# A change to a kernel

A Trainium2 kernel in Tile for eight cores. Each change is traced through the code before it is run; then its result is given, and at the end why.

## The inputs

From the reference program:

~~~python
kernel_name = 'mk_vit_tower_d1_tok_img512_a37709'
~~~

The reference program's inputs, by name, type and shape, before any split over the cores:

~~~text
x: bfloat16 [64, 256, 257, 2]
L0_tok_sqrt_eig: bfloat16 [1, 256, 257]
L0_tok_pct: bfloat16 [257, 256, 256]
L0_attn_K: bfloat16 [512, 512]
L0_attn_temperature: bfloat16 [1]
L0_attn_bias: bfloat16 [1]
L0_ffn_W: bfloat16 [7, 160, 160]
L0_ffn_b: bfloat16 [7, 160]
~~~

## The kernel

This version passes the check below.

~~~python
import ml_dtypes
import numpy as np
import concourse.bass as bass
from concourse import mybir
from concourse.libnrt import PhysicalAddress, get_dma_mask_from_physical, logical_to_physical_core_id
BF = mybir.dt.bfloat16
F32 = mybir.dt.float32
ACT = mybir.ActivationFunctionType
ALU = mybir.AluOpType
AX = mybir.AxisListType
EPS = 1e-5
NI = 8
WIN = (0, 122)
WL = 134
MAGIC = 25165824.0
def input_shard_spec():
    return {}
def rank0_target(arm):
    me = arm.pa.phys
    t = logical_to_physical_core_id(arm.logical - arm.logical % 8)
    return PhysicalAddress.from_phys(t), get_dma_mask_from_physical(me, t), arm.logical % 8
def bf16(a):
    return np.ascontiguousarray(np.asarray(a, np.float32).astype(ml_dtypes.bfloat16))
def constants():
    p = np.arange(128)
    j = np.arange(256)
    f = np.empty((4, 128, 256))
    for par in range(2):
        m = 32 * (p // 16) + 2 * (p % 16) + par
        f[par * 2] = 2 * np.cos(2 * np.pi * np.outer(m, j) / 512)
        f[par * 2 + 1] = -2 * np.sin(2 * np.pi * np.outer(m, j) / 512)
    f[0, 0] = 1
    f[1, 0] = np.cos(np.pi * j)
    ft = f.reshape(512, 256).T.copy()
    ft[:, 0] = 0
    ident = np.zeros((128, 144), np.float32)
    ident[:, 8:136] = np.eye(128)
    band = np.zeros((128, 2, WL), np.float32)
    for a in range(2):
        s = np.arange(128)[:, None] + a * 128
        t = WIN[a] + np.arange(WL)[None]
        band[:, a] = np.where((t >= s - 6) & (t < s + 6), 0.0, -10000.0)
    sel = np.zeros((128, 2, 5), np.float32)
    for q in range(2):
        sel[0, q, q] = 1
        sel[1, q, 2 + q] = 1
        sel[30, q, 4] = 1
    parseval = np.full((128, 4), 2.0)
    parseval[0, 0:2] = 0, 1
    w16 = np.broadcast_to((16 - np.arange(16))[None, None], (128, 4, 16)).reshape(128, 64)
    i16 = np.broadcast_to(2 * np.arange(16)[None, None], (128, 16, 16)).reshape(128, 256)
    return dict(
        f=bf16(f.transpose(1, 0, 2)),
        ft=bf16(ft.reshape(2, 128, 512).transpose(1, 0, 2)),
        small=bf16(np.concatenate([ident, w16, i16, sel.reshape(128, 10), band.reshape(128, 2 * WL), parseval], 1)),
    )
def kernel(tc, ins, outs):
    nc = tc.nc
    E_ = mybir.EngineType
    with tc.manual_schedule(engines={E_.PE, E_.Activation, E_.DVE, E_.Pool}):
        body(tc, nc, ins, outs)
def body(tc, nc, ins, outs):
    x, se, pct, kk = ins["x"], ins["L0_tok_sqrt_eig"], ins["L0_tok_pct"], ins["L0_attn_K"]
    temp, bias, w, b = ins["L0_attn_temperature"], ins["L0_attn_bias"], ins["L0_ffn_W"], ins["L0_ffn_b"]
    out = outs[0]
    pid = nc.partition_id()
    groups = [list(range(8))]
    cst = {k: nc.inline_tensor(v, name="cst_" + k) for k, v in constants().items()}
    cp = tc.alloc_tile_pool(name="consts", bufs=1)
    F = cp.tile([128, 4, 256], BF, name="F")
    bandt = cp.tile([128, 2, WL], F32, name="bandt")
    small = cp.tile([128, 144 + 64 + 256 + 10 + 2 * WL + 4], BF, name="small")
    G = cp.tile([128, 4, 512], BF, name="G")
    WT = cp.tile([128, 5, 160], BF, name="WT")
    WR = cp.tile([128, 5, 160], BF, name="WR")
    WBD = cp.tile([128, 5, 128], BF, name="WBD")
    L0 = cp.tile([5, 2, 160], BF, name="L0")
    W6 = cp.tile([128, 2], BF, name="W6")
    bm = cp.tile([128, 7], F32, name="bm")
    br = cp.tile([128, 7], F32, name="br")
    scal = cp.tile([128, 3], F32, name="scal")
    ones = cp.tile([1, 128], BF, name="ones")
    pw = cp.tile([128, 2], F32, name="pw")
    X0 = cp.tile([128, NI, 2], F32, name="X0")
    X05 = cp.tile([128, NI, 2], F32, name="X05")
    XQ2 = cp.tile([128, NI, 2], F32, name="XQ2")
    msk = cp.tile([128, NI, 2], F32, name="msk")
    yr = cp.tile([128, 8, 1024], BF, name="yr")
    Ps = [cp.tile([128, 2, 256], BF, name=f"P{i}") for i in range(2)]
    ident = small[:, 0:144]
    id1 = small[:, 8:136]
    w16, i16, sel = small[:, 144:208], small[:, 208:464], small[:, 464:474]
    band = small[:, 474 : 474 + 2 * WL].rearrange("p (a t) -> p a t", a=2)
    parseval = small[:, 474 + 2 * WL :]
    yv = yr[:].rearrange("p r (n a g i) -> p r n a g i", n=8, a=2, g=4)
    ps = tc.alloc_tile_pool(name="ps", bufs=8, space=bass.MemoryType.PSUM)
    def bank(dt=F32, shape=(128, 512)):
        return ps.tile(list(shape), dt, name="bank", tag="bank")
    def copy(i, out_, in_):
        (nc.scalar.copy if i % 2 else nc.vector.tensor_copy)(out_, in_)
    pa = tc.alloc_tile_pool(name="pa", bufs=1)
    xt = pa.tile([128, 2, 64, 64], BF, name="xt")
    co = pa.tile([128, 2, 64, 64], BF, name="co")
    pc = pa.tile([128, 8, 4, 2, 256], BF, name="pc")
    ys = pa.tile([128, 8, 1024], BF, name="ys")
    sv = pa.tile([128, 2, 32], BF, name="sv")
    sv2 = pa.tile([128, 2, 32, 2], BF, name="sv2")
    svn = pa.tile([128, 2, 1], BF, name="svn")
    xn = pa.tile([128, 2, 8, 2], BF, name="xn")
    con = pa.tile([128, 2, 8], BF, name="con")
    pn = pa.tile([128, 2, 256], BF, name="pn")
    FT = pa.tile([128, 2, 512], BF, name="FT")
    Ks = pa.tile([128, 4, 512], BF, name="Ks")
    KR = pa.tile([128, 2, 2, 512], BF, name="KR")
    KF = pa.tile([128, 2, 2, 2, 256], BF, name="KF")
    HT = pa.tile([128, 2, 2, 512], BF, name="HT")
    sc = cp.tile([1, 3], BF, name="sc")
    xv = x.rearrange("n (p a) m c -> p a n (m c)", p=128)
    pv = pct.rearrange("m (p a) k -> p m a k", p=128)
    sev = se.rearrange("o (p a) m -> p (o a) m", p=128)
    nc.scalar.dma_start(out=sc[:, 0:1], in_=temp[:].unsqueeze(0))
    nc.scalar.dma_start(out=sc[:, 1:2], in_=bias[:].unsqueeze(0))
    nc.scalar.dma_start(out=sc[:, 2:3], in_=b[6:7, 2:3])
    nc.sync.dma_start(out=sv[:], in_=sev[:, :, bass.ds(pid * 32, 32)])
    for g in range(4):
        for a in range(2):
            nc.sync.dma_start(
                out=xt[:, a, g * 16 : (g + 1) * 16, :], in_=xv[:, a, g * 16 : (g + 1) * 16, bass.ds(pid * 64, 64)]
            )
    pv2 = pct[0:256].rearrange("(m two) (p a) k -> p two m a k", two=2, p=128)
    for g in range(8):
        nc.sync.dma_start(out=pc[:, g], in_=pv2[:, g % 2, bass.ds(pid * 16 + g // 2 * 4, 4)])
    nc.sync.dma_start(out=Ks[:], in_=kk.rearrange("(a p) e -> p a e", p=128))
    for a in range(2):
        nc.sync.dma_start(out=xn[:, a], in_=xv.rearrange("p a n (m c) -> p a n m c", c=2)[:, a, bass.ds(pid * 8, 8), 256])
    nc.sync.dma_start(out=svn[:], in_=sev[:, :, 256:257])
    nc.sync.dma_start(out=pn[:], in_=pv[:, 256])
    nc.sync.dma_start(out=FT[:], in_=cst["ft"][:])
    def late_loads():
        nc.scalar.dma_start(out=small[:], in_=cst["small"][:])
        nc.scalar.dma_start(out=F[:], in_=cst["f"][:])
    nc.vector.memset(ones[:], 1.0)
    nc.vector.memset(pw[:], -0.5)
    nc.gpsimd.memset(WBD[:], 0.0)
    for p in Ps:
        nc.gpsimd.memset(p[:], 0.0)
    def scalars():
        t = bank()
        nc.tensor.matmul(t[:, 0:3], lhsT=ones[:], rhs=sc[:], start=True, stop=True)
        nc.vector.tensor_copy(scal[:], t[:, 0:3])
        nc.vector.tensor_scalar(scal[:, 2:3], scal[:, 2:3], 2.0, None, ALU.mult)
    def weights(i):
        t = bank(BF, (128, 1024))
        nc.tensor.transpose(t[:, 0:128], Wn[:, i, 0:128], id1)
        nc.tensor.transpose(t[:, 128:160], Wn2[:, i, 0:128], id1[0:32, 0:32])
        dst = W0T[:] if i == 0 else WT[:, i - 1] if i < 6 else W6T[:, 0]
        nc.scalar.copy(dst, t[:, 0:160])
        if i == 0:
            t = bank()
            for p in range(2):
                nc.tensor.matmul(t[0:5, p * 160 : p * 160 + 160], lhsT=sel[:, p * 5 : p * 5 + 5], rhs=W0T[:], start=True, stop=True)
            nc.scalar.copy(L0[:], t[0:5, 0:320].rearrange("p (a e) -> p a e", a=2))
            return
        t = bank(BF, (128, 1024))
        for q in range(4):
            nc.tensor.transpose(t[32 * q : 32 * q + 32, 0:128], Wn[:, i, 128:160], id1)
            nc.tensor.transpose(t[32 * q : 32 * q + 32, 128:160], Wn2[:, i, 128:160], id1[0:32, 0:32])
        dst = WR[:, i - 1] if i < 6 else W6T[:, 1]
        nc.vector.tensor_copy(dst, t[:, 0:160])
        if i < 6:
            for q in range(4):
                nc.gpsimd.tensor_copy(
                    WBD[32 * q : 32 * q + 32, i - 1, 32 * q : 32 * q + 32], WR[32 * q : 32 * q + 32, i - 1, 128:160]
                )
        else:
            nc.vector.tensor_scalar(W6[:], W6T[:, :, 2], 2.0, None, ALU.mult)
    def biases():
        t = bank(BF, (128, 1024))
        nc.tensor.transpose(t[:, 0:7], bn[:, 0:128], id1[0:7, 0:7])
        for q in range(4):
            nc.tensor.transpose(t[32 * q : 32 * q + 32, 8:15], bn[:, 128:160], id1[0:7, 0:7])
        nc.vector.tensor_copy(bm[:], t[:, 0:7])
        nc.vector.tensor_copy(br[:], t[:, 8:15])
    scalars()
    nc.vector.tensor_copy(sv2[:], sv[:].unsqueeze(3).to_broadcast([128, 2, 32, 2]))
    for g in range(4):
        for a in range(2):
            sl = slice(g * 16, g * 16 + 16)
            nc.vector.tensor_tensor(
                co[:, a, sl],
                xt[:, a, sl],
                sv2[:, a].rearrange("p m c -> p (m c)").unsqueeze(1).to_broadcast([128, 16, 64]),
                ALU.mult,
            )
    yw = ys[:].rearrange("p s (n a h c i) -> p (s n) a h c i", n=8, a=2, h=2, c=2)
    for g in range(8):
        for kt in range(2):
            t = bank()
            for mi in range(4):
                m = 2 * (g // 2 * 4 + mi) + g % 2
                for a in range(2):
                    nc.tensor.matmul(
                        t[:, mi * 128 : mi * 128 + 128],
                        lhsT=pc[:, g, mi, a, kt * 128 : kt * 128 + 128],
                        rhs=co[:, a, :, 2 * m : 2 * m + 2],
                        start=a == 0,
                        stop=a == 1,
                    )
            i0 = g // 2 * 4
            copy(
                g + kt,
                yw[:, :, kt, g % 2, :, i0 : i0 + 4],
                t[:].rearrange("p (m n c) -> p n c m", m=4, c=2),
            )
    with tc.collective(replica_groups=groups, shared_outs=[yr[:]], sems=1) as cc:
        inc = cc.remote_dma_broadcast_einops(yr[:], ys[:], remote_sem=cc.sems[0], rearrange="R P S F -> S P R F")
        cc.wait_inc(cc.sems[0], inc, acquire=[yr[:]])
    nc.vector.tensor_scalar(con[:, 0], xn[:, 0, :, 0], svn[:, 0], None, ALU.mult)
    nc.vector.tensor_scalar(con[:, 1], xn[:, 1, :, 0], svn[:, 1], None, ALU.mult)
    for h, op in enumerate((ALU.add, ALU.subtract)):
        nc.vector.tensor_tensor(KR[:, h], Ks[:, 0:2], Ks[:, 2:4], op)
    tn = bank()
    for kt in range(2):
        for a in range(2):
            nc.tensor.matmul(
                tn[:, kt * 8 : kt * 8 + 8], lhsT=pn[:, a, kt * 128 : kt * 128 + 128], rhs=con[:, a], start=a == 0, stop=a == 1
            )
    for h, op in enumerate((ALU.add, ALU.subtract)):
        nc.vector.tensor_tensor(KF[:, :, h], KR[:, :, :, 0:256], KR[:, :, :, 256:512], op)
    for h in range(2):
        for e in range(2):
            t = bank()
            for hr in range(2):
                for d in range(2):
                    nc.tensor.matmul(
                        t[:, hr * 256 : hr * 256 + 256],
                        lhsT=KF[:, hr, h, d, e * 128 : e * 128 + 128],
                        rhs=FT[:, d, hr * 256 : hr * 256 + 256],
                        start=d == 0,
                        stop=d == 1,
                    )
            copy(e, HT[:, h, e], t[:])
    late_loads()
    nc.vector.tensor_copy(yv[:, 0, :, :, 1, 0], tn[:, 0:16].rearrange("p (a n) -> p n a", a=2))
    nc.vector.tensor_copy(X0[:], yv[:, 0, :, :, 0, 0])
    nc.vector.memset(yv[:, 0, :, :, 0, 0], 0.0)
    nc.vector.tensor_tensor(XQ2[:], yv[:, 0, :, :, 1, 0], yv[:, 0, :, :, 1, 0], ALU.mult)
    nc.gpsimd.tensor_scalar(X05[:], X0[:], 0.5, None, ALU.add)
    nc.gpsimd.tensor_scalar(bandt[:], band, scal[:, 0:1], None, ALU.mult)
    def second_half(q):
        t = bank()
        for h in range(2):
            for e in range(2):
                nc.tensor.matmul(
                    t[:, h * 256 : h * 256 + 256],
                    lhsT=HT[:, h, e, q * 128 : q * 128 + 128],
                    rhs=FT[:, e, h * 256 : h * 256 + 256],
                    start=e == 0,
                    stop=e == 1,
                )
        copy(q, G[:, q], t[:])
    S = [dict() for _ in range(NI)]
    def squares(n):
        d = S[n]
        ss = cp.tile([128, 2], F32, name="ss", bufs=2)
        junk = cp.tile([128, 512], BF, name="junk")
        for a in range(2):
            nc.scalar.activation(
                junk[:].rearrange("p (r q) -> p r q", r=8),
                yv[:, :, n, a].rearrange("p r g i -> p r (g i)"),
                ACT.Square,
                accum_out=ss[:, a : a + 1],
            )
        d["ss"] = ss
    def stats(n):
        d = S[n]
        ss = d["ss"]
        st = cp.tile([128, 3, 2], F32, name="st", bufs=5)
        d["st"] = st
        nc.vector.scalar_tensor_tensor(st[:, 0], ss[:], 2.0, XQ2[:, n], ALU.mult, ALU.subtract)
        nc.vector.tensor_scalar(st[:, 0], st[:, 0], 0.0, EPS, ALU.max, ALU.add)
        nc.gpsimd.tensor_tensor(st[:, 1], st[:, 0], pw[:], ALU.pow)
    for n in range(2):
        squares(n)
        stats(n)
    for q in range(4):
        second_half(q)
    pa.release()
    pr = tc.alloc_tile_pool(name="pr", bufs=1)
    rb = pr.tile([128, 7, NI, 1024], BF, name="rb")
    rp = pr.tile([128, 7, 2, 256], BF, name="rp")
    ob = pr.tile([128, NI, 2, 512], BF, name="ob")
    pt = pr.tile([128, 2, 256], BF, name="pt")
    inp = pr.tile([5, 4, 256], BF, name="inp")
    pb = tc.alloc_tile_pool(name="pb", bufs=2)
    p1 = tc.alloc_tile_pool(name="p1", bufs=1)
    pw_ = tc.alloc_tile_pool(name="pw", bufs=1)
    Wn = pw_.tile([128, 7, 160], BF, name="Wn")
    Wn2 = pw_.tile([32, 7, 160], BF, name="Wn2")
    W0T = pw_.tile([128, 160], BF, name="W0T")
    W6T = pw_.tile([128, 2, 160], BF, name="W6T")
    bn = pw_.tile([7, 160], BF, name="bn")
    nc.scalar.dma_start(out=Wn[:], in_=w.rearrange("i e d -> e i d")[0:128])
    nc.scalar.dma_start(out=Wn2[:], in_=w.rearrange("i e d -> e i d")[128:160])
    nc.scalar.dma_start(out=bn[:], in_=b[:])
    coll = tc.collective(replica_groups=groups, shared_outs=[rb[:], rp[:]], sems=NI + 2)
    cc2 = coll.__enter__()
    def scale_x(n):
        d = S[n]
        st = d["st"]
        nc.vector.tensor_tensor(st[:, 2], st[:, 0], st[:, 1], ALU.mult)
        Xn = pb.tile([128, 2, 512], BF, name="Xn", bufs=3)
        d["Xn"] = Xn
        for a in range(2):
            nc.vector.tensor_scalar(
                Xn[:, a].rearrange("p (g r i) -> p r g i", g=4, r=8), yv[:, :, n, a], st[:, 1, a : a + 1], None, ALU.mult
            )
    def transpose_x(n):
        d = S[n]
        t = bank(BF, (128, 1024))
        XT = pb.tile([128, 4, 256], BF, name="XT")
        d["XT"] = XT
        for q in range(4):
            for a in range(2):
                nc.tensor.transpose(
                    t[:, q * 256 + a * 128 : q * 256 + a * 128 + 128], d["Xn"][:, a, q * 128 : q * 128 + 128], id1
                )
        nc.vector.tensor_copy(XT[:].rearrange("p q s -> p (q s)"), t[:])
    def key(n):
        d = S[n]
        KY = pb.tile([128, 4, 256], BF, name="KY", bufs=1)
        d["KY"] = KY
        for h in range(2):
            t = bank()
            for e in range(2):
                for q in range(4):
                    nc.tensor.matmul(
                        t[:, e * 256 : e * 256 + 256],
                        lhsT=G[:, q, (h * 2 + e) * 128 : (h * 2 + e) * 128 + 128],
                        rhs=d["XT"][:, q],
                        start=q == 0,
                        stop=q == 3,
                    )
            nc.scalar.copy(KY[:, h * 2 : h * 2 + 2].rearrange("p e s -> p (e s)"), t[:])
    def logits(n):
        d = S[n]
        t = bank()
        tl = t[:, 0 : 2 * WL].rearrange("p (a t) -> p a t", a=2)
        for a in range(2):
            for q in range(4):
                nc.tensor.matmul(
                    tl[:, a],
                    lhsT=d["KY"][:, q, a * 128 : a * 128 + 128],
                    rhs=d["XT"][:, q, WIN[a] : WIN[a] + WL],
                    start=q == 0,
                    stop=q == 3,
                )
        T = p1.tile([128, 2, WL], F32, name="T")
        nc.scalar.activation(T[:], tl, ACT.Tanh, bias=scal[:, 1:2])
        T2 = pb.tile([128, 2, WL], F32, name="T2", bufs=1)
        nc.vector.scalar_tensor_tensor(
            T2[:].rearrange("p a t -> p (a t)"),
            T[:].rearrange("p a t -> p (a t)"),
            scal[:, 0:1],
            bandt[:].rearrange("p a t -> p (a t)"),
            ALU.mult,
            ALU.add,
        )
        mx = pb.tile([128, 5, 2], F32, name="mx", bufs=3)
        nc.vector.tensor_reduce(mx[:, 0], T2[:], AX.X, ALU.max, negate=True)
        d["mx"], d["T2"] = mx, T2
    def softmax(n):
        d = S[n]
        mx = d["mx"]
        for a in range(2):
            nc.scalar.activation(
                Ps[n % 2][:, a, WIN[a] : WIN[a] + WL], d["T2"][:, a], ACT.Exp, bias=mx[:, 0, a : a + 1], accum_out=mx[:, 1, a : a + 1]
            )
    def transpose_p(n):
        d = S[n]
        mx = d["mx"]
        nc.vector.tensor_tensor(mx[:, 2], mx[:, 1], d["st"][:, 2], ALU.mult)
        nc.vector.reciprocal(mx[:, 3], mx[:, 1])
        nc.vector.scalar_tensor_tensor(mx[:, 4], mx[:, 1], EPS, mx[:, 1], ALU.mult, ALU.mult)
        t = bank(BF, (128, 1024))
        for a in range(2):
            for k in range(2):
                nc.tensor.transpose(
                    t[:, k * 256 + a * 128 : k * 256 + a * 128 + 128], Ps[n % 2][:, a, k * 128 : k * 128 + 128], id1
                )
        PT = pb.tile([128, 2, 136], BF, name="PT")
        d["PT"] = PT
        for k in range(2):
            nc.vector.scalar_tensor_tensor(
                PT[:, k],
                ident[:, 8 - 8 * k : 144 - 8 * k],
                d["mx"][:, 2, k : k + 1],
                t[:, k * 376 : k * 376 + 136],
                ALU.mult,
                ALU.add,
            )
    def mix(n):
        d = S[n]
        Z = pb.tile([128, 4, 256], BF, name="Z", bufs=1)
        d["Z"] = Z
        for h in range(2):
            t = bank()
            for e in range(2):
                q = h * 2 + e
                for k in range(2):
                    nc.tensor.matmul(
                        t[:, e * 256 + k * 120 : e * 256 + k * 120 + 136],
                        lhsT=d["Xn"][:, k, q * 128 : q * 128 + 128],
                        rhs=d["PT"][:, k],
                        start=k == 0,
                        stop=k == 1,
                        skip_group_check=True,
                    )
            nc.scalar.copy(Z[:, h * 2 : h * 2 + 2].rearrange("p e s -> p (e s)"), t[:])
    def mix_squares(n):
        d = S[n]
        d["Zq"] = Zq = p1.tile([128, 4, 256], BF, name="Zq")
        nc.gpsimd.tensor_tensor(Zq[:], d["Z"][:], d["Z"][:], ALU.mult)
    def irfft(n):
        d = S[n]
        lv = pb.tile([128, 11, 2], F32, name="lv", bufs=3)
        d["lv"] = lv
        d["h"] = []
        junk = cp.tile([128, 512], BF, name="junk")
        for a in range(2):
            t = bank()
            for h in range(2):
                for c in range(2):
                    q = h * 2 + c
                    nc.tensor.matmul(
                        t[:, h * 256 : h * 256 + 256],
                        lhsT=d["Z"][:, q, a * 128 : a * 128 + 128],
                        rhs=F[:, q],
                        start=c == 0,
                        stop=c == 1,
                    )
            if n == NI - 1:
                nc.scalar.activation(junk[:], t[:], ACT.Square, scale=1.0 / 16, accum_out=lv[:, 0, a : a + 1])
            d["h"].append(t)
    def irfft_var(n):
        d = S[n]
        mx, lv = d["mx"], d["lv"]
        if n < NI - 1:
            t = bank()
            for a in range(2):
                for q in range(4):
                    nc.tensor.matmul(
                        t[:, a : a + 1],
                        lhsT=d["Zq"][:, q, a * 128 : a * 128 + 128],
                        rhs=parseval[:, q : q + 1],
                        start=q == 0,
                        stop=q == 3,
                    )
            d["var"] = t
        nc.vector.tensor_tensor(lv[:, 1], lv[:, 0] if n == NI - 1 else S[n]["var"][:, 0:2], mx[:, 4], ALU.add)
        nc.gpsimd.tensor_tensor(lv[:, 2], lv[:, 1], pw[:], ALU.pow)
    def norm_scale(n):
        d = S[n]
        mx, lv = d["mx"], d["lv"]
        nc.vector.tensor_tensor(lv[:, 3], lv[:, 2], mx[:, 3], ALU.add)
        EO = p1.tile([128, 2, 2, 256], F32, name="EO")
        d["EO"] = EO
        for a in range(2):
            th = d["h"][a][:].rearrange("p (h j) -> p h j", h=2)
            nc.scalar.activation(EO[:, a, 0], th[:, 0], ACT.Identity, bias=X0[:, n, a : a + 1], scale=lv[:, 3, a : a + 1])
            nc.scalar.activation(EO[:, a, 1], th[:, 1], ACT.Identity, scale=lv[:, 3, a : a + 1])
        nc.vector.tensor_tensor(lv[:, 4], lv[:, 1], lv[:, 2], ALU.mult)
        nc.vector.tensor_tensor(lv[:, 5], lv[:, 4], mx[:, 3], ALU.mult)
        nc.vector.scalar_tensor_tensor(lv[:, 6], lv[:, 5], 0.5, X05[:, n], ALU.mult, ALU.add)
        nc.vector.tensor_scalar(lv[:, 7], lv[:, 5], 1.0, None, ALU.add)
        nc.vector.reciprocal(lv[:, 8], lv[:, 7])
    def norm(n):
        d = S[n]
        lv, EO = d["lv"], d["EO"]
        nc.gpsimd.tensor_tensor(ob[:, n, :, 0:256], EO[:, :, 0], EO[:, :, 1], ALU.add)
        nc.gpsimd.tensor_tensor(ob[:, n, :, 256:512], EO[:, :, 0], EO[:, :, 1], ALU.subtract)
    def digits(n):
        d = S[n]
        lv, EO = d["lv"], d["EO"]
        U = p1.tile([128, 2, 128], F32, name="U")
        nc.vector.tensor_tensor(U[:], EO[:, :, 0, 0:128], EO[:, :, 1, 0:128], ALU.add)
        cm = p1.tile([128, 2, 64], BF, name="cm")
        for a in range(2):
            nc.vector.scalar_tensor_tensor(cm[:, a], U[:, a, 64:128], lv[:, 6, a : a + 1], w16, ALU.is_gt, ALU.mult)
        nb = pb.tile([128, 2, 8], F32, name="nb")
        fi = pb.tile([128, 2, 5], BF, name="fi")
        d["fi"] = fi
        nc.vector.tensor_tensor(lv[:, 9], U[:, :, 29], X0[:, n], ALU.subtract)
        nc.vector.tensor_reduce(nb[:, 0], cm[:].rearrange("p a (i t) -> p (a i) t", t=16), AX.X, ALU.max)
        nc.vector.tensor_tensor(lv[:, 10], U[:, :, 0], U[:, :, 1], ALU.min)
        nc.vector.tensor_scalar(nb[:, 1], nb[:, 0], -1.0, 16.0, ALU.mult, ALU.add)
        nc.vector.tensor_tensor(fi[:, :, 4], lv[:, 9], lv[:, 8], ALU.mult)
        nc.vector.scalar_tensor_tensor(
            fi[:, :, 0:4],
            nb[:, 0].rearrange("p (a i) -> p a i", a=2),
            0.0,
            nb[:, 1].rearrange("p (a i) -> p a i", a=2),
            ALU.is_gt,
            ALU.mult,
        )
        nc.vector.tensor_tensor(msk[:, n], lv[:, 10], lv[:, 6], ALU.is_lt)
    def features(n):
        t = bank(BF, (128, 1024))
        for a in range(2):
            nc.tensor.transpose(t[0:5, a * 128 : a * 128 + 128], S[n]["fi"][:, a], id1)
        nc.scalar.copy(inp[:, n % 4], t[0:5, 0:256])
    def relu(i, o, t, bv):
        if i % 2:
            nc.scalar.activation(o, t, ACT.Relu, bias=bv)
        else:
            nc.vector.tensor_scalar(o, t, bv, 0.0, ALU.add, ALU.max)
    def ffn_first(g, st):
        A = fp[0].tile([128, 4, 512], BF, name="A", tag="A")
        R = fp[0].tile([128, 512], BF, name="R", tag="R")
        for j in range(4):
            t = bank()
            for p in range(2):
                nc.tensor.matmul(t[:, p * 256 : p * 256 + 256], lhsT=L0[:, p, 0:128], rhs=inp[:, j], start=True, stop=True)
            relu(j, A[:, j], t[:], bm[:, 0:1])
        tr = bank()
        for p in range(2):
            for j in range(4):
                nc.tensor.matmul(
                    tr[32 * j : 32 * j + 32, p * 256 : p * 256 + 256],
                    lhsT=L0[:, p, 128:160],
                    rhs=inp[:, j],
                    start=True,
                    stop=True,
                )
        relu(0, R[:], tr[:], br[:, 0:1])
        st["A"], st["R"] = A, R
    def ffn_mid(g, st, i):
        A, R = st["A"], st["R"]
        A2 = fp[0].tile([128, 4, 512], BF, name="A", tag="A")
        R2 = fp[0].tile([128, 512], BF, name="R", tag="R")
        ts = [bank() for _ in range(4)]
        for j in range(4):
            nc.tensor.matmul(ts[j][:], lhsT=WT[:, i, 0:128], rhs=A[:, j], start=True, stop=False)
        for j in range(4):
            nc.tensor.matmul(
                ts[j][:],
                lhsT=WR[32 * j : 32 * j + 32, i, 0:128],
                rhs=R[32 * j : 32 * j + 32],
                start=False,
                stop=True,
                tile_position=(32 * j, 0),
            )
        for j in range(4):
            relu(j, A2[:, j], ts[j][:], bm[:, i + 1 : i + 2])
        tr = bank()
        nc.tensor.matmul(tr[:], lhsT=WBD[:, i], rhs=R[:], start=True, stop=False, skip_group_check=True)
        for j in range(4):
            nc.tensor.matmul(
                tr[32 * j : 32 * j + 32],
                lhsT=WT[:, i, 128:160],
                rhs=A[:, j],
                start=False,
                stop=True,
                skip_group_check=True,
                tile_position=(0, 32 * j),
            )
        relu(0, R2[:], tr[:], br[:, i + 1 : i + 2])
        st["A"], st["R"] = A2, R2
    def ffn_last(g, st):
        A, R = st["A"], st["R"]
        t = bank()
        for c in range(16):
            nc.tensor.matmul(
                t[:, c : c + 1],
                lhsT=A[:, c // 4, c % 4 * 128 : c % 4 * 128 + 128],
                rhs=W6[:, 0:1],
                start=True,
                stop=True,
                skip_group_check=True,
            )
        rs = fp[0].tile([128, 3, 16], F32, name="rs", bufs=1)
        t2s = [bank() for _ in range(4)]
        for j in range(4):
            for q in range(4):
                nc.tensor.matmul(
                    t2s[j][:, q : q + 1],
                    lhsT=R[32 * j : 32 * j + 32, q * 128 : q * 128 + 128],
                    rhs=W6[32 * j : 32 * j + 32, 1:2],
                    start=True,
                    stop=True,
                    skip_group_check=True,
                    tile_position=(32 * j, 0),
                )
            nc.vector.tensor_copy(rs[:, 0, j * 4 : j * 4 + 4], t2s[j][:, 0:4])
        nc.vector.scalar_tensor_tensor(rs[:, 1], t[:, 0:16], scal[:, 2:3], rs[:, 0], ALU.add, ALU.add)
        nc.vector.tensor_scalar(rs[:, 0], rs[:, 1], 30.0, 0.0, ALU.min, ALU.max)
        nc.vector.tensor_scalar(rs[:, 1], rs[:, 0], MAGIC, MAGIC, ALU.add, ALU.subtract)
        nc.vector.tensor_tensor(
            rs[:, 2].rearrange("p (j a q) -> p j q a", j=4, a=2),
            rs[:, 1].rearrange("p (j q a) -> p j q a", j=4, a=2),
            msk[:, g * 4 : g * 4 + 4].unsqueeze(2).to_broadcast([128, 4, 2, 2]),
            ALU.add,
        )
        oh = fp[0].tile([128, 16, 16], F32, name="oh", bufs=1)
        nc.vector.tensor_tensor(
            oh[:], i16.rearrange("p (q i) -> p q i", i=16), rs[:, 2].unsqueeze(2).to_broadcast([128, 16, 16]), ALU.is_equal
        )
        nc.vector.scalar_tensor_tensor(
            pt[:, g].rearrange("p (m j) -> p m j", j=32),
            oh[:].rearrange("p (m q) i -> p m (q i)", q=2),
            2.0,
            ob[:, g * 4 : g * 4 + 4, :, 128:160].rearrange("p n a j -> p (n a) j"),
            ALU.mult,
            ALU.add,
        )
    ov = out.rearrange("(r i) (a p) j -> i p r a j", i=NI, p=128)
    op = out.rearrange("(r g i) (a p) j -> g p r (i a) j", g=2, i=4, p=128)
    def send(sem, dst_of, src, got):
        for arm in tc.SwitchCoreId([mybir.EngineType.Pool], n=128):
            dst, mask, rank = rank0_target(arm)
            if rank:
                cc2.remote_dma(
                    dst_of(rank - 1), src, remote_sem=sem, pid=dst.pnc, routing_id=dst.rid, dma_engine_mask=mask
                )
            else:
                cc2.wait_entry_barrier(synchronizes=[])
                total = 0
                for r in range(1, 8):
                    ph = logical_to_physical_core_id(arm.logical + r)
                    total += get_dma_mask_from_physical(ph, dst.phys).bit_count()
                cc2.wait_inc(sem, total, acquire=[got])
    def send_image(n):
        send(cc2.sems[n], lambda r: rb[:, r, n], ob[:, n].rearrange("p a j -> p (a j)"), rb[:, :, n])
        for arm in tc.SwitchCoreId([mybir.EngineType.SP], n=128):
            if arm.logical % 8 == 0:
                nc.sync.dma_start(out=ov[n, :, 0], in_=ob[:, n])
                for r in range(7):
                    nc.sync.dma_start(out=ov[n, :, r + 1], in_=rb[:, r, n].rearrange("p (a j) -> p a j", a=2))
    def send_patch(g):
        send(cc2.sems[NI + g], lambda r: rp[:, r, g], pt[:, g], rp[:, :, g])
        for arm in tc.SwitchCoreId([mybir.EngineType.SP], n=128):
            if arm.logical % 8 == 0:
                for r in range(8):
                    src = pt[:, g] if r == 0 else rp[:, r - 1, g]
                    nc.sync.dma_start(out=op[g, :, r, :, 128:160], in_=src.rearrange("p (m j) -> p m j", j=32))
    units = []
    def unit():
        if units:
            units.pop(0)()
    for i in range(7):
        units.append(lambda i=i: weights(i))
    units.append(biases)
    fp = []
    def ffn_pool():
        pw_.release()
        fp.append(tc.alloc_tile_pool(name="pf", bufs=2))
    scale_x(0)
    transpose_x(0)
    scale_x(1)
    key(0)
    for n in range(NI + 2):
        if n == 4:
            ffn_pool()
        if n + 1 < NI:
            transpose_x(n + 1)
        if n < NI:
            logits(n)
        if n + 2 < NI:
            squares(n + 2)
            stats(n + 2)
        if 1 <= n <= NI:
            irfft(n - 1)
        if 2 <= n:
            digits(n - 2)
        if n < NI:
            softmax(n)
        if n + 1 < NI:
            key(n + 1)
        if 1 <= n <= NI:
            irfft_var(n - 1)
        if 2 <= n:
            features(n - 2)
            if n - 2 in (3, 7):
                g, st = (n - 2) // 4, {}
                units.append(lambda g=g, st=st: ffn_first(g, st))
                for i in range(5):
                    units.append(lambda g=g, st=st, i=i: ffn_mid(g, st, i))
                units.append(lambda g=g, st=st: (ffn_last(g, st), send_patch(g)))
        if n < NI:
            transpose_p(n)
        if 1 <= n <= NI:
            norm_scale(n - 1)
            norm(n - 1)
        unit()
        if n < NI:
            mix(n)
        if n < NI - 1:
            mix_squares(n)
        if n + 2 < NI:
            scale_x(n + 2)
        if 1 <= n <= NI:
            send_image(n - 1)
        unit()
    while units:
        unit()
    coll.__exit__(None, None, None)
    for p in (fp[0], p1, pb, pr, ps, cp):
        p.release()
~~~

## The check

Each version is built for the chip and then run in the instruction-level simulator with its race detector on. The run must end, and the outputs must be finite and agree with the reference within bounds. A version can fail by a data race, a semaphore race, a deadlock, NaN or inf, wrong values, a read of memory that it has not written, or a refusal by the build. The simulator fills memory that was never written with NaN and refuses most reads of bytes that still belong to an earlier tile. Tile gives a tile its slot at its first write; tiles of one tag take their slots in the order in which the code first writes them, while other ready work may be reordered; a deadlock over slots is found when the kernel is built.

## Change 1, to the kernel above

~~~diff
--- before.py
+++ after.py
@@ -75,7 +75,7 @@
     WR = cp.tile([128, 5, 160], BF, name="WR")
     WBD = cp.tile([128, 5, 128], BF, name="WBD")
     L0 = cp.tile([5, 2, 160], BF, name="L0")
-    W6 = cp.tile([128, 2], BF, name="W6")
+    W6 = cp.tile([128, 5], BF, name="W6")
     bm = cp.tile([128, 7], F32, name="bm")
     br = cp.tile([128, 7], F32, name="br")
     scal = cp.tile([128, 3], F32, name="scal")
@@ -84,7 +84,7 @@
     X0 = cp.tile([128, NI, 2], F32, name="X0")
     X05 = cp.tile([128, NI, 2], F32, name="X05")
     XQ2 = cp.tile([128, NI, 2], F32, name="XQ2")
-    msk = cp.tile([128, NI, 2], F32, name="msk")
+    msk = cp.tile([128, 2, 2, 4], F32, name="msk")
     yr = cp.tile([128, 8, 1024], BF, name="yr")
     Ps = [cp.tile([128, 2, 256], BF, name=f"P{i}") for i in range(2)]
     ident = small[:, 0:144]
@@ -129,7 +129,9 @@
             )
     pv2 = pct[0:256].rearrange("(m two) (p a) k -> p two m a k", two=2, p=128)
     for g in range(8):
-        nc.sync.dma_start(out=pc[:, g], in_=pv2[:, g % 2, bass.ds(pid * 16 + g // 2 * 4, 4)])
+        for h in range(0, 4, 2 if g == 7 else 4):
+            c = 2 if g == 7 else 4
+            nc.sync.dma_start(out=pc[:, g, h : h + c], in_=pv2[:, g % 2, bass.ds(pid * 16 + g // 2 * 4 + h, c)])
     nc.sync.dma_start(out=Ks[:], in_=kk.rearrange("(a p) e -> p a e", p=128))
     for a in range(2):
         nc.sync.dma_start(out=xn[:, a], in_=xv.rearrange("p a n (m c) -> p a n m c", c=2)[:, a, bass.ds(pid * 8, 8), 256])
@@ -142,6 +144,7 @@
     nc.vector.memset(ones[:], 1.0)
     nc.vector.memset(pw[:], -0.5)
     nc.gpsimd.memset(WBD[:], 0.0)
+    nc.gpsimd.memset(W6[:], 0.0)
     for p in Ps:
         nc.gpsimd.memset(p[:], 0.0)
     def scalars():
@@ -173,7 +176,10 @@
                     WBD[32 * q : 32 * q + 32, i - 1, 32 * q : 32 * q + 32], WR[32 * q : 32 * q + 32, i - 1, 128:160]
                 )
         else:
-            nc.vector.tensor_scalar(W6[:], W6T[:, :, 2], 2.0, None, ALU.mult)
+            nc.vector.tensor_scalar(W6[:, 0:1], W6T[:, 0, 2:3], 2.0, None, ALU.mult)
+            for q in range(4):
+                rows = slice(32 * q, 32 * q + 32)
+                nc.vector.tensor_scalar(W6[rows, q + 1 : q + 2], W6T[rows, 1, 2:3], 2.0, None, ALU.mult)
     def biases():
         t = bank(BF, (128, 1024))
         nc.tensor.transpose(t[:, 0:7], bn[:, 0:128], id1[0:7, 0:7])
@@ -246,7 +252,6 @@
     nc.vector.memset(yv[:, 0, :, :, 0, 0], 0.0)
     nc.vector.tensor_tensor(XQ2[:], yv[:, 0, :, :, 1, 0], yv[:, 0, :, :, 1, 0], ALU.mult)
     nc.gpsimd.tensor_scalar(X05[:], X0[:], 0.5, None, ALU.add)
-    nc.gpsimd.tensor_scalar(bandt[:], band, scal[:, 0:1], None, ALU.mult)
     def second_half(q):
         t = bank()
         for h in range(2):
@@ -280,11 +285,26 @@
         nc.vector.scalar_tensor_tensor(st[:, 0], ss[:], 2.0, XQ2[:, n], ALU.mult, ALU.subtract)
         nc.vector.tensor_scalar(st[:, 0], st[:, 0], 0.0, EPS, ALU.max, ALU.add)
         nc.gpsimd.tensor_tensor(st[:, 1], st[:, 0], pw[:], ALU.pow)
-    for n in range(2):
-        squares(n)
-        stats(n)
-    for q in range(4):
-        second_half(q)
+    def scale_x(n):
+        d = S[n]
+        st = d["st"]
+        nc.vector.tensor_tensor(st[:, 2], st[:, 0], st[:, 1], ALU.mult)
+        Xn = cp.tile([128, 2, 512], BF, name="Xn", bufs=3)
+        d["Xn"] = Xn
+        for a in range(2):
+            nc.vector.tensor_scalar(
+                Xn[:, a].rearrange("p (g r i) -> p r g i", g=4, r=8), yv[:, :, n, a], st[:, 1, a : a + 1], None, ALU.mult
+            )
+    squares(0)
+    squares(1)
+    second_half(0)
+    stats(0)
+    second_half(1)
+    second_half(2)
+    scale_x(0)
+    stats(1)
+    nc.gpsimd.tensor_scalar(bandt[:], band, scal[:, 0:1], None, ALU.mult)
+    second_half(3)
     pa.release()
     pr = tc.alloc_tile_pool(name="pr", bufs=1)
     rb = pr.tile([128, 7, NI, 1024], BF, name="rb")
@@ -305,16 +325,6 @@
     nc.scalar.dma_start(out=bn[:], in_=b[:])
     coll = tc.collective(replica_groups=groups, shared_outs=[rb[:], rp[:]], sems=NI + 2)
     cc2 = coll.__enter__()
-    def scale_x(n):
-        d = S[n]
-        st = d["st"]
-        nc.vector.tensor_tensor(st[:, 2], st[:, 0], st[:, 1], ALU.mult)
-        Xn = pb.tile([128, 2, 512], BF, name="Xn", bufs=3)
-        d["Xn"] = Xn
-        for a in range(2):
-            nc.vector.tensor_scalar(
-                Xn[:, a].rearrange("p (g r i) -> p r g i", g=4, r=8), yv[:, :, n, a], st[:, 1, a : a + 1], None, ALU.mult
-            )
     def transpose_x(n):
         d = S[n]
         t = bank(BF, (128, 1024))
@@ -326,11 +336,12 @@
                     t[:, q * 256 + a * 128 : q * 256 + a * 128 + 128], d["Xn"][:, a, q * 128 : q * 128 + 128], id1
                 )
         nc.vector.tensor_copy(XT[:].rearrange("p q s -> p (q s)"), t[:])
-    def key(n):
-        d = S[n]
-        KY = pb.tile([128, 4, 256], BF, name="KY", bufs=1)
-        d["KY"] = KY
-        for h in range(2):
+    def key(n, h):
+        d = S[n]
+        if h == 0:
+            d["KY"] = pb.tile([128, 4, 256], BF, name="KY", bufs=1)
+        KY = d["KY"]
+        if True:
             t = bank()
             for e in range(2):
                 for q in range(4):
@@ -468,7 +479,10 @@
         for a in range(2):
             th = d["h"][a][:].rearrange("p (h j) -> p h j", h=2)
             nc.scalar.activation(EO[:, a, 0], th[:, 0], ACT.Identity, bias=X0[:, n, a : a + 1], scale=lv[:, 3, a : a + 1])
-            nc.scalar.activation(EO[:, a, 1], th[:, 1], ACT.Identity, scale=lv[:, 3, a : a + 1])
+            if n == NI - 1:
+                nc.vector.tensor_scalar(EO[:, a, 1], th[:, 1], lv[:, 3, a : a + 1], None, ALU.mult)
+            else:
+                nc.scalar.activation(EO[:, a, 1], th[:, 1], ACT.Identity, scale=lv[:, 3, a : a + 1])
         nc.vector.tensor_tensor(lv[:, 4], lv[:, 1], lv[:, 2], ALU.mult)
         nc.vector.tensor_tensor(lv[:, 5], lv[:, 4], mx[:, 3], ALU.mult)
         nc.vector.scalar_tensor_tensor(lv[:, 6], lv[:, 5], 0.5, X05[:, n], ALU.mult, ALU.add)
@@ -503,7 +517,8 @@
             ALU.is_gt,
             ALU.mult,
         )
-        nc.vector.tensor_tensor(msk[:, n], lv[:, 10], lv[:, 6], ALU.is_lt)
+        nc.vector.tensor_tensor(lv[:, 10], lv[:, 10], lv[:, 6], ALU.is_lt)
+        nc.vector.tensor_scalar(msk[:, n // 4, :, n % 4], lv[:, 10], -64.0, -MAGIC, ALU.mult, ALU.add)
     def features(n):
         t = bank(BF, (128, 1024))
         for a in range(2):
@@ -569,41 +584,37 @@
     def ffn_last(g, st):
         A, R = st["A"], st["R"]
         t = bank()
-        for c in range(16):
-            nc.tensor.matmul(
-                t[:, c : c + 1],
-                lhsT=A[:, c // 4, c % 4 * 128 : c % 4 * 128 + 128],
-                rhs=W6[:, 0:1],
-                start=True,
-                stop=True,
-                skip_group_check=True,
-            )
-        rs = fp[0].tile([128, 3, 16], F32, name="rs", bufs=1)
-        t2s = [bank() for _ in range(4)]
         for j in range(4):
             for q in range(4):
                 nc.tensor.matmul(
-                    t2s[j][:, q : q + 1],
-                    lhsT=R[32 * j : 32 * j + 32, q * 128 : q * 128 + 128],
-                    rhs=W6[32 * j : 32 * j + 32, 1:2],
-                    start=True,
-                    stop=True,
+                    t[:, q * 4 + j : q * 4 + j + 1],
+                    lhsT=A[:, j, q * 128 : q * 128 + 128],
+                    rhs=W6[:, 0:1],
+                    start=j == 0 and q == 0,
+                    stop=False,
                     skip_group_check=True,
-                    tile_position=(32 * j, 0),
                 )
-            nc.vector.tensor_copy(rs[:, 0, j * 4 : j * 4 + 4], t2s[j][:, 0:4])
-        nc.vector.scalar_tensor_tensor(rs[:, 1], t[:, 0:16], scal[:, 2:3], rs[:, 0], ALU.add, ALU.add)
-        nc.vector.tensor_scalar(rs[:, 0], rs[:, 1], 30.0, 0.0, ALU.min, ALU.max)
-        nc.vector.tensor_scalar(rs[:, 1], rs[:, 0], MAGIC, MAGIC, ALU.add, ALU.subtract)
+        for q in range(4):
+            nc.tensor.matmul(
+                t[:, q * 4 : q * 4 + 4],
+                lhsT=R[:, q * 128 : q * 128 + 128],
+                rhs=W6[:, 1:5],
+                start=False,
+                stop=q == 3,
+                skip_group_check=True,
+            )
+        rs = fp[0].tile([128, 2, 16], F32, name="rs", bufs=1)
+        nc.vector.tensor_scalar(rs[:, 0], t[:, 0:16], scal[:, 2:3], 30.0, ALU.add, ALU.min)
+        nc.vector.tensor_scalar(rs[:, 0], rs[:, 0], 0.0, MAGIC, ALU.max, ALU.add)
         nc.vector.tensor_tensor(
-            rs[:, 2].rearrange("p (j a q) -> p j q a", j=4, a=2),
-            rs[:, 1].rearrange("p (j q a) -> p j q a", j=4, a=2),
-            msk[:, g * 4 : g * 4 + 4].unsqueeze(2).to_broadcast([128, 4, 2, 2]),
+            rs[:, 1].rearrange("p (j a q) -> p q a j", j=4, a=2),
+            rs[:, 0].rearrange("p (q a j) -> p q a j", q=2, a=2),
+            msk[:, g].unsqueeze(1).to_broadcast([128, 2, 2, 4]),
             ALU.add,
         )
         oh = fp[0].tile([128, 16, 16], F32, name="oh", bufs=1)
         nc.vector.tensor_tensor(
-            oh[:], i16.rearrange("p (q i) -> p q i", i=16), rs[:, 2].unsqueeze(2).to_broadcast([128, 16, 16]), ALU.is_equal
+            oh[:], i16.rearrange("p (q i) -> p q i", i=16), rs[:, 1].unsqueeze(2).to_broadcast([128, 16, 16]), ALU.is_equal
         )
         nc.vector.scalar_tensor_tensor(
             pt[:, g].rearrange("p (m j) -> p m j", j=32),
@@ -654,53 +665,65 @@
     def ffn_pool():
         pw_.release()
         fp.append(tc.alloc_tile_pool(name="pf", bufs=2))
-    scale_x(0)
+    def queue_ffn(g):
+        st = {}
+        units.append(lambda: ffn_first(g, st))
+        for i in range(5):
+            units.append(lambda i=i: ffn_mid(g, st, i))
+        units.append(lambda: (ffn_last(g, st), send_patch(g)))
     transpose_x(0)
     scale_x(1)
-    key(0)
-    for n in range(NI + 2):
+    key(0, 0)
+    key(0, 1)
+    for n in range(NI):
         if n == 4:
             ffn_pool()
         if n + 1 < NI:
             transpose_x(n + 1)
-        if n < NI:
-            logits(n)
+        logits(n)
         if n + 2 < NI:
             squares(n + 2)
             stats(n + 2)
-        if 1 <= n <= NI:
+        if n >= 2:
+            digits(n - 2)
+        softmax(n)
+        if n + 2 < NI:
+            scale_x(n + 2)
+        if n + 1 < NI:
+            key(n + 1, 0)
+        if n >= 1:
             irfft(n - 1)
-        if 2 <= n:
-            digits(n - 2)
-        if n < NI:
-            softmax(n)
+            irfft_var(n - 1)
+        transpose_p(n)
         if n + 1 < NI:
-            key(n + 1)
-        if 1 <= n <= NI:
-            irfft_var(n - 1)
-        if 2 <= n:
+            key(n + 1, 1)
+        if n >= 2:
             features(n - 2)
-            if n - 2 in (3, 7):
-                g, st = (n - 2) // 4, {}
-                units.append(lambda g=g, st=st: ffn_first(g, st))
-                for i in range(5):
-                    units.append(lambda g=g, st=st, i=i: ffn_mid(g, st, i))
-                units.append(lambda g=g, st=st: (ffn_last(g, st), send_patch(g)))
-        if n < NI:
-            transpose_p(n)
-        if 1 <= n <= NI:
+            if n == 5:
+                queue_ffn(0)
+        if n >= 1:
             norm_scale(n - 1)
             norm(n - 1)
         unit()
-        if n < NI:
-            mix(n)
+        mix(n)
         if n < NI - 1:
             mix_squares(n)
-        if n + 2 < NI:
-            scale_x(n + 2)
-        if 1 <= n <= NI:
+        if n >= 1:
             send_image(n - 1)
-        unit()
+        if n < NI - 1:
+            unit()
+    irfft(7)
+    irfft_var(7)
+    digits(6)
+    norm_scale(7)
+    norm(7)
+    unit()
+    features(6)
+    digits(7)
+    unit()
+    send_image(7)
+    features(7)
+    queue_ffn(1)
     while units:
         unit()
     coll.__exit__(None, None, None)
~~~

### Trace

Step 1. The diff, hunk by hunk.
- W6 grows from [128,2] to [128,5]; msk becomes [128,2,2,4].
- The pc load for g=7 splits into two DMAs.
- W6 gets a Pool memset, then five DVE writes.
- The bandt write moves later.
- `scale_x` moves up; Xn moves from pb to cp, still `bufs=3`. The prologue is reordered.
- `key` is split by h.
- `norm_scale(7)` puts one half of each bank on DVE.
- `digits` encodes the mask as -64·m - MAGIC.
- `ffn_last` uses one PSUM bank with one start; rs is [128,2,16].
- The main loop runs to NI, with a written-out epilogue and `queue_ffn`.

Step 2. pc split. For g<7, `range(0, 4, 4)` gives h=0, c=4, as before. For g=7, h=0 and h=2 with c=2 fill pc[:,7,0:2] and pc[:,7,2:4]. The source starts at pid*16+12+h; for pid 7 and h=2 it covers 126..127 of 128. Both are written before the matmuls of g=7 and tracked by Tile.

Step 3. W6. Column 0 takes W6T[:,0,2:3]. Column q+1 takes rows 32q..32q+31 of W6T[:,1,2:3]; source and destination both start at partition 32q. The other cells hold zero from `nc.gpsimd.memset(W6[:], 0.0)`, issued long before `weights(6)`, and the overlap gives the dependency. W6T[:,1] is filled on all 128 rows by the eight transposes and the copy above. Every read cell is written.

Step 4. Does the single start in `ffn_last` leave stale sums? The first matmul, j=0, q=0, writes column 0 on 128 partitions with start. The Trainium skill's PSUM page says this clears the written bits of the whole 2 KiB bank on the quadrants written, here all four. The next fifteen, start=False, write columns 4, 8, 12, 1, 5, ..., 15: each is met once with a clear bit, so it overwrites and sets the bit. The four R matmuls then add to columns 4q..4q+3. Matmuls complete in program order, so an add never precedes its base. The stop flag sits only on the last one, but `skip_group_check=True` is on all twenty and stop has no effect on data. No stale value enters.

Step 5. Are the sums right? R rows 32j..32j+31 hold image j. W6 column 1+j is nonzero only there, so output column q*4+j gets image j's remainder, matching A[:,j] at the same q. R is written on all rows by `relu(0, R2[:], ...)`, so zero weights meet finite numbers.

Step 6. Index order in rs. The 512 axis is parity*256 + a*128, so q=2·parity+a and a column is parity*8+a*4+j. The view `"p (q a j) -> p q a j"` with q=2, a=2 reads exactly that. The output goes to j*4+a*2+parity, which is the old layout. `msk[:, g].unsqueeze(1)` is [128,1,2,4], ordered (a, j), and `digits` writes `msk[:, n // 4, :, n % 4]`, which agrees. Each operand has three free dims, as the replaced instruction had.

Step 7. Rounding. MAGIC is 1.5·2^24, where fp32 spacing is 2. Clamped value plus MAGIC rounds to MAGIC+2k. Mask 0 gives -MAGIC and the sum is 2k. Mask 1 gives -25165888, even and exact, and the sum is 2k-64, between -64 and -34. That never equals an entry 0..30 of i16; the old mask made an odd number with the same effect. The bias now follows the complete sum, only a rounding change. The in-place `is_lt` on lv[:,10] is elementwise at equal addresses.

Step 8. Does `norm_scale(7)` collide? ACT reads th[:,0] while DVE reads th[:,1], one bank, the same quadrants. The skill says even two reads by different engines collide. Both address the same tile, and Tile's bank tracker serialises any same-bank pair of two engines within a tensor; the DVE read is therefore ordered behind the ACT read. DVE has one PSUM input and an SBUF fp32 scalar, which is legal. The two halves of EO are disjoint.

Step 9. Space. Late bytes per partition: pr is 114688+7168+16384+1024+2048 = 141312. cp with Xn's 6144 is about 40250; pb without it about 10900; p1 8496; pf about 11400. The sum is near 212360, against about 208 KiB. This is close, so the delta decides: Xn takes 6144 out of pb and into cp, W6's 4 or 10 bytes stay within one small padded tile, msk keeps 64 bytes, and rs falls from 192 to 128. The late total does not grow. While pa is live, about 102 KiB plus 40 KiB is far from full.

Step 10. Xn slots. Iteration n makes Xn(n+2) after `softmax(n)`, reusing the slot of Xn(n-1). Its last reader is `mix(n-1)`, in the preceding iteration. Trip 0 takes the third slot; trip 5 writes Xn(7) over Xn(4) after mix(4). Xn(0) in cp survives `pa.release()`.

Step 11. Prologue. ss has two slots for squares(0), squares(1). Pool runs pow 0, pow 1, then bandt; DVE runs stats(0), scale_x(0), stats(1), with G copies between. scale_x(0) needs only pow 0. bandt is ready before `logits(0)`. No cycle.

Step 12. Other slots in the loop. KY has one buffer: `key(n+1, 0)` copies after `logits(n)` has been issued, and half 1 is written before `logits(n+1)`. irfft(n-1) reads Z before mix(n) rewrites it; irfft_var reads Zq before mix_squares(n). digits(n-2) reads EO before norm_scale(n-1) rewrites it. Banks: two h tiles wait from irfft to norm_scale while var, transpose_p, key half and features allocate four more; six of eight, so no slot cycle.

Step 13. Units. Trips 0..3 use two each, eight in all, so `ffn_pool()` at n=4 releases pw after weights and biases. queue_ffn(0) at n=5, after features(3), adds seven: trip 5 runs first and mid 0, trip 6 mid 1 and 2, trip 7 mid 3; the epilogue's two calls run mid 4 and last. features(6), features(7) precede ffn_first(1). ffn_first(0) ran in trip 5, before features(4) overwrote inp[:,0].

Step 14. Epilogue and sends. digits(6) reads EO(6) before norm_scale(7); digits(7) follows it. Each core's Pool issues norm(7), send_patch(0), send_image(7), later send_patch(1). Rank 0 waits on increments that the others send without waiting on rank 0 beyond the entry barrier. Each semaphore keeps one message kind. Patch 0 follows images 0..3, patch 1 follows image 7, so overlapping output columns are written in the needed order.

Step 15. Nothing found fails. The riskiest new access is the single-start accumulation in `ffn_last`, closed by `start=j == 0 and q == 0` clearing the whole bank; next is the ACT/DVE bank sharing in norm_scale(7), closed by Tile's serialisation. The forecast is a pass, with small residual doubt over the tight space total and the builder.

Verdict before the run: it passes the check (chance of passing: 88 in 100).

### Result

The version passed the check.

## Why change 1 passed

A near version deadlocked:

~~~text
concourse.bass_interp.DeadlockException: Deadlock detected!
Tile EO_3732 (needed by I-3733, InstActivation from kernel.py::481) is waiting for a slot of tag 'EO' (without tag= or offset=, a tile's tag is its name) of pool 'p1' (bufs=1); all of that tag's slots are held by EO_3366.
If the tiles on a line above must be live at the same time, raise bufs= for their tag or give some of them another tag.
Core 0, ins I-3734, InstTensorScalarPtr from kernel.py::483 deadlocked waiting for instruction I-3733, InstActivation from kernel.py::481 to complete in instruction I-3734
[cut]
~~~

From that version to this one:

~~~diff
--- before.py
+++ after.py
@@ -715,8 +715,8 @@
     irfft(7)
     irfft_var(7)
-    unit()
+    digits(6)
     norm_scale(7)
     norm(7)
-    digits(6)
+    unit()
     features(6)
     digits(7)
~~~

EO has one buffer: `EO = p1.tile([128, 2, 2, 256], F32, name="EO")` in a pool with `bufs=1`. EO(6) still has a reader, the `U` addition in `digits(6)` on DVE. `norm_scale(7)` first writes EO(7) and needs that slot. The change replaces the loop's tail with a written-out epilogue, so their order there is set by hand; `digits(6)` before `norm_scale(7)` keeps it right.

The near version wrote `norm_scale(7)`, `norm(7)`, then `digits(6)`. Its message says EO_3732, needed by the activation I-3733, waits for the slot held by EO_3366. I-3734, the DVE `tensor_scalar` for n == 7, waits for I-3733. EO_3366 is likely EO(6), and its remaining reader sits behind I-3734 on DVE, whose order `tc.manual_schedule` likely fixes as written; the Trainium skill calls the engine's queue strict FIFO. The slot is never released: a cycle. The swap removes it.

The earlier passing kernel was protected by its loop, which places `digits(n - 2)` before `norm_scale(n - 1)`, also at n = 8. The rule, that a new tile waits until the old one's last reader is done, comes from the code's buffer count and the message.

On a chip. No chip run of this version is shown, and a pass in the simulator leaves that open.

The trace in hindsight. The forecast was right. Step 14 decided it: `digits(6) reads EO(6) before norm_scale(7)`; step 12 gives the same order inside the loop. One loose step, 14: "Rank 0 waits on increments". `cc2.wait_inc` executes nothing by default; only rank 0's later accesses of the acquired rb or rp slices, here its output DMAs, and the kernel's end wait for the count. The same step's "written in the needed order" rests on issue order and on unprinted tracking of `out`; the Trainium skill says DMAs of one queue are not ordered by it. Recounted: step 13's seven units and step 9's total of about 212360 stand. Step 9 has a unit slip: pa's tiles sum to 101860 bytes, about 99.5 KiB and not 102 KiB, which leaves its conclusion unchanged. The result settles the tight space and, for the simulator only, the accumulation in step 4. The near message shows the DVE operation waiting for the activation, the order that step 8 expected, but does not say whether the shared bank or the EO tile without a slot makes it wait.

To carry over. When a loop's tail is unrolled and reordered by hand, check for each `bufs=1` tile that every reader of the old tile is issued before the next tile's first write, especially where that reader would queue on an engine behind an instruction needing the new tile.
